# Re-planned last iterations of a software-pipelined macaron kernel, with the second FFN's hidden activations alternating between both halves of the `hs` buffer

A Trainium2 kernel in raw Bass, reviewed for correctness before it was run.

## The reference

~~~python
import numpy as np
import jax
import jax.numpy as jnp
def _softmax(x, axis=-1):
    return jax.nn.softmax(x, axis=axis)
def _gelu(x):
    return jax.nn.gelu(x, approximate=True)
def _silu(x):
    return jax.nn.silu(x)
def _sigmoid(x):
    return jax.nn.sigmoid(x)
def _layernorm(x, axis=-1, eps=1e-05):
    m = jnp.mean(x, axis=axis, keepdims=True)
    v = jnp.var(x, axis=axis, keepdims=True)
    return (x - m) / jnp.sqrt(v + eps)
def _scatter_add(tgt, idx, src, axis=0):
    return tgt.at[idx].add(src)
def _segment_sum(src, seg, n):
    return jax.ops.segment_sum(src, seg, n)
kernel_name = 'mk_macaron_d1_jaxref_r8_e6e42c'
def setup_inputs(seed: int=0):
    np.random.seed(seed)
    _w = jnp.asarray
    def _L0_attn_setup():
        import jax, jax.numpy as jnp
        import numpy as np
        H = 128
        D_IN = 256
        N = 16
        K = 4
        R = 128
        EPS = 1e-06
        def _rmsnorm(x, w):
            var = jnp.mean(jnp.square(x), axis=-1, keepdims=True)
            return x * jax.lax.rsqrt(var + EPS) * w
        def _selective_scan(x, dt, Bm, Cm, A_log, D_param):
            A = -jnp.exp(A_log)
            def step(h, inp):
                dt_t, B_t, C_t, x_t = inp
                dA = jnp.exp(dt_t[..., None] * A[None])
                h = dA * h + (dt_t * x_t)[..., None] * B_t[:, None, :]
                y = jnp.einsum('bdn,bn->bd', h, C_t)
                return (h, y)
            B_, L_, d = x.shape
            h0 = jnp.zeros((B_, d, A.shape[1]), jnp.float32)
            xs = (dt.swapaxes(0, 1), Bm.swapaxes(0, 1), Cm.swapaxes(0, 1), x.swapaxes(0, 1))
            _, ys = jax.lax.scan(step, h0, xs)
            return ys.swapaxes(0, 1) + D_param * x
        key = jax.random.key(seed)
        ks = jax.random.split(key, 12)
        B, L = (2, 256)
        s = lambda *sh: 1.0 / np.sqrt(sh[-1])
        inp = {'x': jax.random.normal(ks[0], (B, L, H), jnp.float32), 'norm_w': jnp.ones((H,), jnp.float32), 'in_proj_w': jax.random.normal(ks[1], (2 * D_IN, H), jnp.float32) * s(H), 'conv_w': jax.random.normal(ks[2], (D_IN, 1, K), jnp.float32) * s(K), 'conv_b': jnp.zeros((D_IN,), jnp.float32), 'x_proj_w': jax.random.normal(ks[3], (R + 2 * N, D_IN), jnp.float32) * s(D_IN), 'dt_proj_w': jax.random.normal(ks[4], (D_IN, R), jnp.float32) * D_IN ** (-0.5), 'dt_proj_b': jax.random.uniform(ks[5], (D_IN,), jnp.float32, 0.001, 0.1), 'A_log': jnp.log(jnp.broadcast_to(jnp.arange(1, N + 1, dtype=jnp.float32), (D_IN, N))), 'D_param': jnp.ones((D_IN,), jnp.float32), 'out_proj_w': jax.random.normal(ks[6], (H, D_IN), jnp.float32) * s(D_IN)}
        return inp
    _L0_attn_in = _L0_attn_setup()
    def _L0_ffn_setup():
        import jax, jax.numpy as jnp
        import numpy as np
        H = 128
        I = 128
        E = 8
        key = jax.random.key(seed)
        ks = jax.random.split(key, 8)
        s = 0.02
        x = jax.random.normal(ks[0], (4, 256, H), dtype=jnp.float32)
        Wg = jax.random.normal(ks[1], (H, E), dtype=jnp.float32) * s
        bg = jnp.zeros((E,), dtype=jnp.float32)
        W1 = jax.random.normal(ks[2], (E, H, I), dtype=jnp.float32) * s
        b1 = jnp.zeros((E, I), dtype=jnp.float32)
        W2 = jax.random.normal(ks[3], (E, I, H), dtype=jnp.float32) * s
        b2 = jnp.zeros((E, H), dtype=jnp.float32)
        return {'x': x, 'Wg': Wg, 'bg': bg, 'W1': W1, 'b1': b1, 'W2': W2, 'b2': b2}
    _L0_ffn_in = _L0_ffn_setup()
    _d = {'L0_attn_x': _L0_attn_in['x'], 'L0_attn_norm_w': _L0_attn_in['norm_w'], 'L0_attn_in_proj_w': _L0_attn_in['in_proj_w'], 'L0_attn_conv_w': _L0_attn_in['conv_w'], 'L0_attn_conv_b': _L0_attn_in['conv_b'], 'L0_attn_x_proj_w': _L0_attn_in['x_proj_w'], 'L0_attn_dt_proj_w': _L0_attn_in['dt_proj_w'], 'L0_attn_dt_proj_b': _L0_attn_in['dt_proj_b'], 'L0_attn_A_log': _L0_attn_in['A_log'], 'L0_attn_D_param': _L0_attn_in['D_param'], 'L0_attn_out_proj_w': _L0_attn_in['out_proj_w'], 'L0_ffn_Wg': _L0_ffn_in['Wg'], 'L0_ffn_bg': _L0_ffn_in['bg'], 'L0_ffn_W1': _L0_ffn_in['W1'], 'L0_ffn_b1': _L0_ffn_in['b1'], 'L0_ffn_W2': _L0_ffn_in['W2'], 'L0_ffn_b2': _L0_ffn_in['b2']}
    _x0 = _d['L0_attn_x']
    _d['L0_attn_x'] = jax.random.normal(jax.random.fold_in(jax.random.key(seed), 1), (32, 256, 128), dtype=_x0.dtype)
    del _x0
    return _d
def reference(L0_attn_x, L0_attn_norm_w, L0_attn_in_proj_w, L0_attn_conv_w, L0_attn_conv_b, L0_attn_x_proj_w, L0_attn_dt_proj_w, L0_attn_dt_proj_b, L0_attn_A_log, L0_attn_D_param, L0_attn_out_proj_w, L0_ffn_Wg, L0_ffn_bg, L0_ffn_W1, L0_ffn_b1, L0_ffn_W2, L0_ffn_b2):
    def _L0_attn_ref(x, norm_w, in_proj_w, conv_w, conv_b, x_proj_w, dt_proj_w, dt_proj_b, A_log, D_param, out_proj_w):
        import jax, jax.numpy as jnp
        import numpy as np
        H = 128
        D_IN = 256
        N = 16
        K = 4
        R = 128
        EPS = 1e-06
        def _rmsnorm(x, w):
            var = jnp.mean(jnp.square(x), axis=-1, keepdims=True)
            return x * jax.lax.rsqrt(var + EPS) * w
        def _selective_scan(x, dt, Bm, Cm, A_log, D_param):
            A = -jnp.exp(A_log)
            def step(h, inp):
                dt_t, B_t, C_t, x_t = inp
                dA = jnp.exp(dt_t[..., None] * A[None])
                h = dA * h + (dt_t * x_t)[..., None] * B_t[:, None, :]
                y = jnp.einsum('bdn,bn->bd', h, C_t)
                return (h, y)
            B_, L_, d = x.shape
            h0 = jnp.zeros((B_, d, A.shape[1]), jnp.float32)
            xs = (dt.swapaxes(0, 1), Bm.swapaxes(0, 1), Cm.swapaxes(0, 1), x.swapaxes(0, 1))
            _, ys = jax.lax.scan(step, h0, xs)
            return ys.swapaxes(0, 1) + D_param * x
        residual = x
        xn = _rmsnorm(x, norm_w)
        xz = xn @ in_proj_w.T
        x_path, z_path = jnp.split(xz, 2, axis=-1)
        xc = x_path.swapaxes(1, 2)
        xc = jax.lax.conv_general_dilated(xc, conv_w, window_strides=(1,), padding=[(K - 1, 0)], feature_group_count=D_IN, dimension_numbers=('NCH', 'OIH', 'NCH'))
        xc = xc + conv_b[None, :, None]
        x_path = jax.nn.silu(xc.swapaxes(1, 2))
        x_dbl = x_path @ x_proj_w.T
        dt_x, Bm, Cm = (x_dbl[..., :R], x_dbl[..., R:R + N], x_dbl[..., R + N:])
        dt = jax.nn.softplus(dt_x @ dt_proj_w.T + dt_proj_b)
        y = _selective_scan(x_path.astype(jnp.float32), dt.astype(jnp.float32), Bm.astype(jnp.float32), Cm.astype(jnp.float32), A_log.astype(jnp.float32), D_param.astype(jnp.float32))
        y = y.astype(x.dtype) * jax.nn.silu(z_path)
        return y @ out_proj_w.T + residual
    def _L0_ffn_ref(x, Wg, bg, W1, b1, W2, b2):
        import jax, jax.numpy as jnp
        import numpy as np
        H = 128
        I = 128
        E = 8
        B, S, Hd = x.shape
        xf = x.reshape(-1, Hd)
        logits = xf @ Wg + bg
        gates = jax.nn.softmax(logits, axis=-1)
        idx = jnp.argmax(gates, axis=-1)
        h = jax.nn.gelu(jnp.einsum('th,ehi->tei', xf, W1) + b1, approximate=False)
        y = jnp.einsum('tei,eih->teh', h, W2) + b2
        out = jnp.take_along_axis(y, idx[:, None, None], axis=1)[:, 0, :]
        return out.reshape(B, S, Hd)
    x = L0_attn_x
    x = x + 0.5 * _L0_ffn_ref(_layernorm(x, axis=-1), L0_ffn_Wg, L0_ffn_bg, L0_ffn_W1, L0_ffn_b1, L0_ffn_W2, L0_ffn_b2)
    x = x + _L0_attn_ref(_layernorm(x, axis=-1), L0_attn_norm_w, L0_attn_in_proj_w, L0_attn_conv_w, L0_attn_conv_b, L0_attn_x_proj_w, L0_attn_dt_proj_w, L0_attn_dt_proj_b, L0_attn_A_log, L0_attn_D_param, L0_attn_out_proj_w)
    x = x + 0.5 * _L0_ffn_ref(_layernorm(x, axis=-1), L0_ffn_Wg, L0_ffn_bg, L0_ffn_W1, L0_ffn_b1, L0_ffn_W2, L0_ffn_b2)
    return x
_drawn_inputs = setup_inputs
def setup_inputs(seed=0):
    import zlib
    import numpy as np
    out = dict(_drawn_inputs(seed))
    spreads = {'L0_attn_norm_w': (1.0, 0.2),
     'L0_attn_conv_b': (0.0, 0.1),
     'L0_attn_D_param': (1.0, 0.2),
     'L0_ffn_bg': (0.0, 0.1),
     'L0_ffn_b1': (0.0, 0.8),
     'L0_ffn_b2': (0.0, 0.1)}
    factors = {'L0_attn_dt_proj_b': 8.0, 'L0_ffn_W1': 2.864}
    for name, (base, spread) in spreads.items():
        noise = np.random.default_rng([zlib.crc32(name.encode()), seed]).standard_normal(out[name].shape)
        drawn = base * np.exp(spread * noise) if base else spread * noise
        out[name] = jnp.asarray(drawn.astype(out[name].dtype))
    for name, factor in factors.items():
        out[name] = (out[name] * factor).astype(out[name].dtype)
    return out
~~~

## The kernel before

This version passed the check below.

Parts that the change does not touch are left out, as marked.

~~~python
from contextlib import ExitStack
import concourse.bass as bass
import numpy as np
from concourse import mybir
F32 = mybir.dt.float32
BF16 = mybir.dt.bfloat16
ALU = mybir.AluOpType
ACT = mybir.ActivationFunctionType
AX_X = mybir.AxisListType.X
P = 128
H = 128
L = 256
NTOK = 32 * L
CH = 2 * L
NB = CH // L
J = CH // P
NCH = NTOK // CH
DI = 256
HF = DI // P
N = 16
K = 4
R = 128
E = 8
BIG = 1.0e30
LN_EPS, RMS_EPS = 1e-5, 1e-6
NQ, GG, D32 = 4, 4, 32
SLOTS = 16
UN = 2 * SLOTS
FAR, A_TOP = 1.0e36, -1.0e-30
XR = 8
HR = 8
NA = 3
LEAD_X = 1
LEAD_P = 3
EXP_LN = "natural_log_exp_and_others"
FIRST, LAST = -4, NCH
LN_OFF = {0: 3, 1: -1}
BANK = {"ln_f1": 0, "z0": 0, "bc": 0, "dt0": 0, "gate_f2": 0, "ln_p": 0, "x0": 0,
        "gate_f1": 1, "z1": 1, "dt1": 1, "oh_f1": 1, "ln_f2": 1, "oh_f2": 1, "x1": 1, "out": None}
OFF = {"ln_f1": 3, "gate_f1": 3, "oh_f1": 3, "ln_p": 2, "x1": 2, "x0": 2, "z0": 1, "z1": 1, "bc": 1, "dt1": 1, "dt0": 1,
       "out": -1, "ln_f2": -1, "gate_f2": -1, "oh_f2": -1}
class Plan:
    def __init__(self, stages=(), w1=(), direct=(), w2=(), act=None, dve=None, pool=None, sp=None):
        self.pe_at = {name: (slot, k) for name, slot, k in stages}
        self.g_seq = [name for name, *_ in sorted(stages, key=lambda use: use[1:])]
        self.w1_order = sorted((s, k, w, e, off) for w, e, s, k, _, _, off in w1)
        self.w1_takes = sorted((s, k, w, e, off) for w, e, _, _, s, k, off in w1)
        self.direct, self.w2 = direct, w2
        self.act, self.dve, self.pool, self.sp = act or {}, dve or {}, pool or {}, sp or {}
    def w1_units(self, s, k):
        return [(w, e, off) for at, j, w, e, off in self.w1_order if (at, j) == (s, k)]
    def w1_copies(self, s, k):
        return [(w, e, off) for at, j, w, e, off in self.w1_takes if (at, j) == (s, k)]
    def direct_units(self, s, k):
        return [(w, e, off) for w, e, at, j, _, off in self.direct if (at, j) == (s, k)]
    def direct_gelus(self, s):
        return [(w, e, off) for w, e, _, _, at, off in self.direct if at == s]
    def w2_units(self, s, k):
        return [(w, e, off) for w, e, at, j, off in self.w2 if (at, j) == (s, k)]
def experts(*places):
    return list(zip(range(E), places))
STEADY = Plan(
    stages=[("ln_f1", 0, 0), ("gate_f1", 0, 2), ("z0", 1, 0), ("z1", 1, 2), ("out", 2, 2), ("bc", 4, 1), ("dt1", 5, 0),
            ("dt0", 5, 1), ("oh_f1", 5, 1), ("ln_f2", 9, 0), ("gate_f2", 10, 1), ("oh_f2", 12, 0), ("ln_p", 13, 0),
            ("x1", 14, 0), ("x0", 14, 1)],
    w1=[*[(0, e, *at, 3) for e, at in experts((8, 0, 8, 0), (9, 0, 9, 0), (10, 0, 10, 0), (10, 2, 10, 3), (10, 3, 10, 3),
                                              (11, 1, 11, 0), (12, 0, 12, 0), (12, 2, 13, 0))],
        *[(1, e, *at) for e, at in experts((14, 1, 14, 0, -1), (15, 0, 15, 0, -1), (15, 1, 15, 1, -1), (15, 3, 15, 3, -1),
                                           (1, 0, 0, 2, -2), (2, 0, 2, 1, -2), (3, 0, 3, 0, -2), (4, 1, 4, 1, -2))]],
    w2=[*[(0, e, s, 1, 2) for e, s in experts(5, 6, 7, 7, 8, 8, 9, 9)],
        *[(1, e, *at) for e, at in experts((13, 0, -2), (14, 1, -2), (15, 1, -2), (15, 2, -2), (0, 1, -3), (0, 1, -3),
                                           (1, 1, -3), (2, 1, -3))]],
    act={"silu": 3.0, "bc": 4.0, "dt1": 5.0, "dt0": 5.5, "soft": 6.0, "gelu_f2": [(10.5, -2)], "ln_f2": 9.5, "ln_p": 13.0,
         "taps": 14.0, "gelu_f1": 15.5},
    dve={"gate_f1": 1.25, "gated1": 1.25, "y_f2": [(3.5, -3)], "out": 3.25, "stats_f2": 4.0, "oh_f1": 7.0, "gated0": 9.5,
         "y_f1": 10.0, "stats_p": 10.5, "gate_f2": 11.0, "stats_f1": 12.0, "oh_f2": 12.0, "tap01": 15.0, "tap2": 15.5},
    pool={"root_f2": 5.5, "norm_f2": 6.0, "dt": 7.0, "dtx": 7.5, "root_p": 11.0, "norm_p": 11.0, "res_p": 12.5,
          "root_f1": 12.5, "norm_f1": 13.0},
    sp={"x_out": [(5, -3)], "x_in": 5, "bc": 5, "b0": 8, "dt": 8, "b1": 10, "c0": 10, "b2": 12, "c1": 12, "b3": 14,
        "dtx1": 14, "c2": 14, "dt1": 15, "c3": 15})
FILL = {
    -4: Plan(dve={"stats_f1": 0}, pool={"root_f1": 0, "norm_f1": 1}),
    -3: Plan(
        stages=[("ln_f1", 0, 0), ("gate_f1", 0, 1), ("oh_f1", 1, 0)],
        direct=[(0, e, 2 + e, 1, 2 + e, 3) for e in range(E)],
        w2=[(0, e, 4 + e, 2, 3) for e in range(E)],
        act={"ln_f1": 0}, dve={"gate_f1": 0, "oh_f1": 1, "stats_f1": 2}, pool={"root_f1": 0, "norm_f1": 1},
        sp={"x_in": 0}),
    -2: Plan(
        stages=[("ln_f1", 0, 0), ("gate_f1", 0, 1), ("oh_f1", 1, 0), ("ln_p", 6, 0), ("x1", 7, 0), ("x0", 7, 1)],
        direct=[(0, e, *at, 3) for e, at in experts((2, 1, 2), (3, 1, 3), (4, 1, 4), (5, 1, 5), (6, 1, 7), (8, 1, 8),
                                                    (9, 1, 9), (10, 1, 10))],
        act={"ln_f1": 0, "ln_p": 6, "taps": 7.5},
        dve={"gate_f1": 0, "y_f1": 1, "stats_p": 1.5, "oh_f1": 2, "stats_f1": 3, "tap01": 8, "tap2": 8.5},
        pool={"root_p": 1, "norm_p": 1.5, "res_p": 1.5, "root_f1": 5, "norm_f1": 6}, sp={"x_in": 0}),
    -1: Plan(
        stages=[("z1", 0, 0), ("z0", 0, 1), ("bc", 2, 0), ("dt1", 3, 0), ("dt0", 3, 1), ("ln_f1", 4, 0), ("gate_f1", 5, 0),
                ("oh_f1", 6, 0), ("ln_p", 10, 0), ("x1", 11, 0), ("x0", 11, 1)],
        w1=[(0, e, 7 + e, 1, 7 + e, 0, 3) for e in range(E)],
        w2=[(0, e, s, 1, 2) for e, s in experts(1, 1, 4, 4, 4, 5, 5, 5)],
        act={"silu": 0, "bc": 2, "dt1": 3, "dt0": 3, "soft": 3.5, "ln_f1": 4.5, "ln_p": 10.5, "taps": 11.5, "gelu_f1": 15.5},
        dve={"gate_f1": 5, "y_f1": 6, "stats_p": 6.5, "oh_f1": 7, "stats_f1": 8, "tap01": 12, "tap2": 12.5},
        pool={"dt": 4, "dtx": 4.5, "root_p": 6.5, "norm_p": 7, "res_p": 7, "root_f1": 9, "norm_f1": 10},
        sp={"x_in": 0, "bc": 2, "b0": 3, "b1": 3, "c0": 3, "b2": 4, "c1": 4, "b3": 5, "c2": 5, "c3": 5, "dt": 6, "dtx1": 7,
            "dt1": 7}),
}
FINAL = Plan(
    stages=[("out", 2, 2), ("ln_f2", 6, 0), ("gate_f2", 7, 0), ("oh_f2", 8, 0)],
    w1=[*[(1, 4 + k, *at, -2) for k, at in enumerate([(1, 0, 0, 2), (2, 0, 2, 0), (2, 1, 2, 2), (3, 0, 3, 0)])],
        *[(1, e, *at, -1) for e, at in experts((9, 0, 9, 1), (9, 2, 10, 1), (10, 2, 11, 1), (11, 2, 12, 1), (12, 2, 13, 1),
                                               (13, 2, 14, 0), (14, 1, 14, 2), (15, 1, 15, 0))]],
    w2=[*[(1, e, s, 1, -3) for e, s in zip(range(4, E), (0, 0, 1, 2))],
        *[(1, e, s, 1, -2) for e, s in experts(5, 6, 6, 7, 7, 8, 8, 9)]],
    act={"gelu_f2": [(3.5, -2), (15.5, -1)], "ln_f2": 6.0},
    dve={"gated1": 1.5, "out": 3.25, "y_f2": [(3.5, -3), (10.5, -2)], "stats_f2": 4.0, "gate_f2": 8.0, "oh_f2": 9.0,
         "gated0": 9.5},
    pool={"root_f2": 5.0, "norm_f2": 5.5}, sp={"x_out": [(5, -3), (12, -2)]})
DRAIN = Plan(
    stages=[("out", 1, 0), ("ln_f2", 4, 0), ("gate_f2", 5, 0), ("oh_f2", 6, 0)],
    direct=[(1, e, 7 + e, 1, 7 + e, -1) for e in range(E)],
    w2=[(1, 0, 0, 1, -2), (1, 1, 0, 1, -2), *[(1, e, 1, 1, -2) for e in range(2, E)],
        *[(1, e, 9 + e, 2, -1) for e in range(6)], (1, 6, 15, 1, -1), (1, 7, 15, 1, -1)],
    act={"ln_f2": 4.5},
    dve={"gated1": 0.5, "out": 1.5, "stats_f2": 2, "y_f2": [(3, -2), (15.5, -1)], "gate_f2": 5, "oh_f2": 6.5},
    pool={"root_f2": 2, "norm_f2": 2.5}, sp={"x_out": [(4, -2), (15, -1)]})
def plan_of(i):
    return {**FILL, NCH - 1: FINAL, NCH: DRAIN}.get(i, STEADY)
DIRECT = [(0, 0), (0, 1), (1, NCH - 1)]
RB = 1 + NA
IN_PY = [(0, 4), (0, 6)]
EARLY = {(15, 0): 2, (5, 1): 14}
EARLY_B = {2: (6, 7)}
D_AT = {(8, 1): 0, (10, 3): 1}
POOL_C = (1, 2, 5, 9, 14)
NP = len(POOL_C)
NV = UN - 2 * NP
def has(i, off):
    return 0 <= i + off < NCH
def g_uses(i, name):
    n = sum(BANK[use] == BANK[name] and has(k, OFF[use]) for k in range(FIRST, i) for use in plan_of(k).g_seq)
    seq = plan_of(i).g_seq
    return n + sum(BANK[use] == BANK[name] and has(i, OFF[use]) for use in seq[:seq.index(name)])
def in_py(plan, w, e):
    return plan is STEADY and (w, e) in IN_PY
def w1_uses(i, w, e, off):
    def count(k, order):
        return sum(has(k, off) and not in_py(plan_of(k), v, u) for *_, v, u, off in order)
    order = plan_of(i).w1_order
    at = [unit[2:] for unit in order].index((w, e, off))
    return sum(count(k, plan_of(k).w1_order) for k in range(FIRST, i)) + count(i, order[:at])
def direct_no(w, chunk, e):
    return E * DIRECT.index((w, chunk)) + e
def on_pool(s):
    return sum(m in POOL_C for m in range(s))
def on_dve(u):
    return sum(m // 2 not in POOL_C for m in range(u))
def place(s):
    return s // 8, s % 8 // 2, s % 2
class Iteration:
    def __init__(self, i0):
        self.i0 = i0
        self.plan = plan_of(i0)
    def has(self, off):
        return has(self.i0, off)
    def wait(self, eng, sem, off, each, k):
        n = each * (self.i0 + off) + k
        if n > 0:
            eng.wait_ge(sem, n)
    def wait_full(self, eng, g_full, name):
        eng.wait_ge(g_full[BANK[name]], g_uses(self.i0, name) + 1)
    def wait_read(self, eng, g_free, name):
        eng.wait_ge(g_free[BANK[name]], g_uses(self.i0, name) + 1)
    def wait_free(self, eng, g_free, name):
        n = g_uses(self.i0, name)
        if n > 0:
# ... lines 176 to 190 left out
def macaron_kernel(nc, x, winT, wx, wxT, wdtT, woT, norm_w, conv_w, conv_b, dt_b, a_log, d_param,
                   wg, bg, w1, b1, w2, b2, ident, rank, diag, block, bc_dram, out):
    dt_dram = nc.dram_tensor("dt_rows", (2, D32, HF, GG, CH), F32, kind="Internal").ap()
    dtx_dram = nc.dram_tensor("dtx_rows", (2, D32, HF, GG, CH), F32, kind="Internal").ap()
    with ExitStack() as ctx:
        def sb(name, shape, dt=F32):
            return ctx.enter_context(nc.sbuf_tensor(name, shape, dt))
        def psum(name, shape):
            return ctx.enter_context(nc.psum_tensor(name, shape, F32))
        def sem(name):
            return ctx.enter_context(nc.semaphore(name))
        X = sb("X", [P, XR * J, H])
# ... lines 203 to 211 left out
        A = sb("A", [P, HF, GG, NQ])
        D = sb("D", [P, HF])
# ... lines 214 to 217 left out
        W1 = sb("W1", [P, E, P])
        W2 = sb("W2", [P, E, H])
        b_part = sb("b_part", [3 * E, 2, P], BF16)
        Lm = sb("Lm", [3 * E, E, P], BF16)
# ... lines 222 to 239 left out
        ohT = sb("ohT", [3 * E, 2, 2, CH], BF16)
        hs = sb("hs", [P, 2, E, CH])
        xrT = sb("xrT", [P, CH])
        xs = sb("xs", [P, 2, HF, NB, L])
        zs = sb("zs", [P, 2, HF, CH])
        sp = sb("sp", [P, HF, CH])
        dt = sb("dt", [P, HF, NB, L])
        dtx = sb("dtx", [P, HF, CH])
# ... lines 248 to 260 left out
        G = [psum(f"G{b}", [P, CH]) for b in range(2)]
        PH = psum("PH", [P, CH])
        PY = psum("PY", [P, CH])
        Y = psum("Y", [P, CH])
        dA = [psum(f"dA{k}", [P, CH]) for k in range(NA)]
        Gb = [g[:, :].bitcast(BF16) for g in G]
        id_in = sem("id_in")
# ... lines 268 to 278 left out
        direct_full = sem("direct_full")
        direct_done = sem("direct_done")
        x_in = sem("x_in")
        x_out = sem("x_out")
        g_full = [sem(f"g{b}_full") for b in range(2)]
        g_free = [sem(f"g{b}_free") for b in range(2)]
# ... lines 285 to 292 left out
        ph_full = sem("ph_full")
        ph_free = sem("ph_free")
        py_full = sem("py_full")
        py_free = sem("py_free")
# ... lines 297 to 336 left out
        N_ZERO = 4
        N_MASK = 6
        N_SET = 4
        blk = ctx.enter_context(nc.Block())
        @blk.sync
        def _(sp_):
# ... lines 343 to 348 left out
            for dst, src in mask_parts:
                sp_.dma_start(dst, src).then_inc(mask_in, 16)
            sp_.dma_start(W1[:, :, :], w1.rearrange("e h i -> h e i")).then_inc(w1_in, 16)
            sp_.dma_start(W2[:, :, :], w2.rearrange("e i h -> i e h")).then_inc(w2_in, 16)
            for dst, src in rest:
                sp_.dma_start(dst, src).then_inc(rest_in, 16)
            def load_x(it):
                dst, src = X[:, it.tiles(4), :], xd[:, J * (it.i0 + 4):J * (it.i0 + 5), :]
                it.wait(sp_, x_out, 4 - XR, 16, 16)
                it.wait(sp_, x_in, 4, 16, 0)
                sp_.dma_start(dst, src).then_inc(x_in, 16)
            def store_x(it, off):
                dst, src = od[:, J * (it.i0 + off):J * (it.i0 + off + 1), :], X[:, it.tiles(off), :]
                it.wait(sp_, y_added[1], off, 1, 1)
                sp_.dma_start(dst, src).then_inc(x_out, 16)
            def store_bc(it):
                it.wait_read(sp_, g_free, "bc")
                sp_.dma_start(bc_dram[(it.i0 + 1) % 2], bcT[:, :]).then_inc(bc_stored, 16)
            def fetch_b(it, q):
# ... lines 368 to 398 left out
            def body(it):
                at = it.plan.sp
                for s in range(SLOTS):
                    for t, off in at.get("x_out", ()):
                        if t == s and it.has(off):
                            store_x(it, off)
                    if s == at.get("x_in") and it.has(4):
                        load_x(it)
                    if not it.has(1):
                        continue
                    if s == at.get("bc"):
                        store_bc(it)
                    if s == at.get("b0"):
# ... lines 412 to 421 left out
                    if s == at.get("dtx1"):
                        fetch_dtx(it, 1)
                    if s == at.get("dt1"):
                        fetch_dt(it, 1)
                    if s == at.get("c3"):
                        fetch_c(it, 3)
            schedule(body)
            sp_.wait_ge(x_out, 16 * NCH)
            sp_.wait_ge(bc_stored, 16 * NCH)
        @blk.tensor
        def _(pe):
            d_bank = [PH, *dA]
            def transposes(it, name, src):
                b = BANK[name]
                it.wait_free(pe, g_free, name)
                for j in range(J):
                    last = nc.tensor.transpose(G[b][:, P * j:P * (j + 1)], src(j), Id[:, :])
                last.then_inc(g_full[b], 1)
            def product(it, name, rows, terms):
                b = BANK[name]
                it.wait_free(pe, g_free, name)
                for k, (lhsT, rhs) in enumerate(terms):
                    last = nc.tensor.matmul(G[b][0:rows, :], lhsT, rhs, start=k == 0, stop=k == len(terms) - 1)
                last.then_inc(g_full[b], 1)
            def first_product(it, w, e, off):
                if not it.has(off):
                    return
                if e == 0:
                    made = it if off == LN_OFF[w] else it.before()
                    made.wait_read(pe, g_free, f"oh_f{w + 1}")
                if (w, e, it.i0 + off) == (0, 0, batched[0]):
                    pe.wait_ge(direct_done, E * batched[0])
                if in_py(it.plan, w, e):
                    it.wait(pe, y_added[0], off - 1, 1, 1)
                    it.wait(pe, py_free, 0, len(IN_PY), IN_PY.index((w, e)))
                    bank, full = PY, py_full
                else:
                    it.wait_unit(pe, ph_free, w, e, off, 0)
                    bank, full = PH, ph_full
                nc.tensor.matmul(bank[:, :], Lm[:, e, :], ohT[:, w, (it.i0 + off) % 2, :], start=True, stop=False)
                nc.tensor.matmul(bank[:, :], W1[:, e, :], xnT[:, w, :], start=False, stop=True).then_inc(full, 1)
            def direct_product(it, w, e, off):
                n = direct_no(w, it.i0 + off, e)
                if e == 0:
                    it.wait_read(pe, g_free, f"oh_f{w + 1}")
                if e == 0 and w == 1:
                    it.before().wait_unit(pe, ph_free, 1, E - 1, -1, 1)
                if n >= RB:
                    pe.wait_ge(direct_done, n - RB + 1)
                bank = d_bank[n % RB]
                nc.tensor.matmul(bank[:, :], Lm[:, e, :], ohT[:, w, (it.i0 + off) % 2, :], start=True, stop=False)
                nc.tensor.matmul(bank[:, :], W1[:, e, :], xnT[:, w, :], start=False, stop=True).then_inc(direct_full, 1)
            def second_product(it, w, e, off):
                if not it.has(off):
                    return
                if e == 0:
                    if w == 0:
                        it.wait(pe, y_added[1], -3, 1, 1) if it.has(-3) else it.wait(pe, y_added[0], off - 1, 1, 1)
                    else:
                        it.wait(pe, y_added[0], 2, 1, 1) if it.has(2) else it.wait(pe, y_added[1], off - 1, 1, 1)
                        if it.has(3):
                            it.wait(pe, py_free, 0, len(IN_PY), len(IN_PY))
                if (w, it.i0 + off) in DIRECT:
                    pe.wait_ge(direct_done, direct_no(w, it.i0 + off, e) + 1)
                else:
                    it.wait(pe, gelu[w], off - batched[w], 2, e // 4 + 1)
                for j in range(J):
                    if e == 0:
                        nc.tensor.matmul(PY[:, P * j:P * (j + 1)], ohT[:, w, (it.i0 + off) % 2, P * j:P * (j + 1)],
                                         b_part[:, 1, :], start=j == 0, stop=False)
                    last = nc.tensor.matmul(PY[:, P * j:P * (j + 1)], hs[:, w, e, P * j:P * (j + 1)], W2[:, e, :],
                                            start=False, stop=e == E - 1 and j == J - 1)
                last.then_inc(w2_done[w], 1)
            def sum_states(it, off, k):
                h, q, _ = place(2 * k)
                if k == 0:
                    it.wait(pe, out_read, off - 1, 1, 1)
                it.wait(pe, prod, off, NV, on_dve(4 * k + 4))
                it.wait(pe, prod_p, off, NP, on_pool(2 * k + 2))
                for g in range(GG):
                    last = nc.tensor.matmul(Y[D32 * g:D32 * (g + 1), :], Sel[:, :], hb[:, (2 * k + g // 2) % HR, g % 2],
                                            start=k == 0, stop=q == NQ - 1)
                last.then_inc(summed, 1)
            def combine():
                pe.wait_ge(rest_in, 16 * len(rest))
                for k in range(HF):
                    last = nc.tensor.matmul(Y[:, DI * k:DI * (k + 1)], Wx[:, P * k:P * (k + 1)], Wdt,
                                            start=True, stop=True)
                last.then_inc(combined, 1)
            def skip_term(it, h):
                if h == 1:
                    it.wait(pe, gated, 0, HF, 1)
                nc.tensor.matmul(Y[:, :], Dd[:, h, :], xs[:, it.i0 % 2, h].rearrange("p b l -> p (b l)"),
                                 start=h == 1, stop=False)
            def stages(it, s, at):
                def now(name):
                    return it.plan.pe_at.get(name) == (s, at) and it.has(OFF[name])
                for h in range(HF):
                    if now(f"x{h}"):
                        if h == 1:
                            it.wait_read(pe, g_free, "ln_p")
                        product(it, f"x{h}", P, [(Win[:, P * h:P * (h + 1)], xrT[:, :])])
                    if now(f"z{h}"):
                        product(it, f"z{h}", P, [(Wz[:, h, :], xrT[:, :])])
                if now("out"):
                    it.wait(pe, gated, -1, HF, HF)
                    for j in range(J):
                        for h in range(HF):
                            last = nc.tensor.matmul(Y[:, P * j:P * (j + 1)], y2[:, h, P * j:P * (j + 1)],
                                                    Wo[:, h, :], start=h == 0, stop=h == HF - 1)
                    last.then_inc(out_made, 1)
                xsc = xs[:, (it.i0 + 1) % 2].rearrange("p h b l -> p h (b l)")
                if now("bc"):
                    it.wait(pe, silu_x, 1, 1, 1)
                    product(it, "bc", 2 * N, [(Wbc[:, h, :], xsc[:, h, :]) for h in range(HF)])
                for h in range(HF):
                    if now(f"dt{h}"):
                        product(it, f"dt{h}", P, [(Wxdt[:, k, P * h:P * (h + 1)], xsc[:, k, :]) for k in range(HF)])
                for w in range(2):
# ... lines 541 to 543 left out
                    if now(f"gate_f{w + 1}"):
# ... lines 545 to 548 left out
                        for j in range(J):
                            last = nc.tensor.matmul(G[b][:, E * j:E * (j + 1)], xnT[:, w, P * j:P * (j + 1)],
                                                    Wg[:, :], start=True, stop=True)
                        last.then_inc(g_full[b], 1)
                    if now(f"oh_f{w + 1}"):
# ... lines 554 to 557 left out
                        for j in range(J):
                            last = nc.tensor.transpose(Gb[b][0:3 * E, P * j:P * (j + 1)],
                                                       oh[:, w, j].rearrange("p r e -> p (r e)"), Idb[:, :])
                        last.then_inc(g_full[b], 1)
                if now("ln_p"):
                    it.wait(pe, xr_ready, 2, 1, 1)
                    transposes(it, "ln_p", lambda j: xr[:, j, :])
            def body(it):
                if it.i0 == -3:
# ... lines 567 to 570 left out
                for s in range(SLOTS):
# ... lines 572 to 580 left out
                    if (it.i0, s) == (-2, 11):
                        combine()
                    stages(it, s, 0)
                    for unit in it.plan.w1_units(s, 0):
                        first_product(it, *unit)
                    for unit in it.plan.w2_units(s, 0):
                        second_product(it, *unit)
                    stages(it, s, 1)
                    if s == 0 and it.has(-1):
                        sum_states(it, -1, 7)
                    if s % 2 == 1 and s > 1 and it.has(0):
                        sum_states(it, 0, (s - 3) // 2)
                    for k in (1, 2, 3):
                        if (s, k) in D_AT and it.has(0):
                            skip_term(it, D_AT[s, k])
                        for unit in it.plan.w1_units(s, k):
                            first_product(it, *unit)
                        for unit in it.plan.direct_units(s, k):
                            direct_product(it, *unit)
                        for unit in it.plan.w2_units(s, k):
                            second_product(it, *unit)
                    stages(it, s, 2)
            schedule(body)
        @blk.scalar
        def _(act):
            def copy_out(it, name, dst, rows=P):
                b = BANK[name]
                it.wait_full(act, g_full, name)
                nc.scalar.copy(dst, G[b][0:rows, :]).then_inc(g_free[b], 1)
            def take_first(it, w, e, off):
                if not it.has(off):
                    return
                it.wait(act, w2_done[w], off - 1, E, e + 1)
                if in_py(it.plan, w, e):
                    it.wait(act, py_full, 0, len(IN_PY), IN_PY.index((w, e)) + 1)
                    nc.scalar.copy(hs[:, w, e, :], PY[:, :]).then_inc(py_free, 1)
                else:
                    it.wait_unit(act, ph_full, w, e, off, 1)
                    nc.scalar.copy(hs[:, w, e, :], PH[:, :]).then_inc(ph_free, 1)
            def take_units(it, s, k):
                for unit in it.plan.w1_copies(s, k):
                    take_first(it, *unit)
            def take_direct(it, w, e, off):
                n = direct_no(w, it.i0 + off, e)
                it.wait(act, w2_done[w], off - 1, E, e + 1)
                act.wait_ge(direct_full, n + 1)
                nc.scalar.activation(hs[:, w, e, :], [PH, *dA][n % RB][:, :], ACT.Gelu).then_inc(direct_done, 1)
            def gelus(it, w, s, off):
                if it.has(off):
                    it.wait_unit(act, ph_free, w, E - 1, off, 1)
                    if w == 0 and it.plan is STEADY:
                        it.wait(act, py_free, 0, len(IN_PY), len(IN_PY))
                for k in range(2):
                    if it.has(off):
                        a = hs[:, w, 4 * k:4 * (k + 1)].rearrange("p e t -> p (e t)")
                        nc.scalar.activation(a, a, ACT.Gelu).then_inc(gelu[w], 1)
                    if k == 0:
                        take_units(it, s, 3)
                        if w == 0 and it.has(off + 1) and it.next().plan is STEADY:
                            copy_out(it.next(), "ln_f1", xnT[:, 0, :])
                if it.has(off) and (it.plan, off) != (FINAL, -1):
                    nc.scalar.preload_act_table_set(EXP_LN)
            def make_decay(it, off, u):
                s = u // 2
                h, q, m = place(s)
                g = 2 * m + u % 2
                if s % 8 == 0 and u % 2 == 0:
                    it.wait(act, dt_in[h], off, 16, 16)
                last = [v for v in range(u) if v % NA == u % NA]
                if last:
                    back, v = 0, last[-1]
                else:
                    back, v = 1, [v for v in range(UN) if v % NA == u % NA][-1]
                if v // 2 in POOL_C:
                    it.wait(act, scan, off - back, UN, v + 1)
                else:
                    it.wait(act, prod, off - back, NV, on_dve(v + 1))
                nc.scalar.activation(dA[u % NA][:, :], dt_rep[:, h, g, :], ACT.Exp,
                                     scale=A[:, h, g, q:q + 1]).then_inc(decay, 1)
            def x_silu(it, c):
                it.wait(act, conv, 1, 2 * (K - 1), 2 * (K - 1))
                nc.scalar.activation(xs[:, c], xs[:, c], ACT.Silu).then_inc(silu_x, 1)
            def stages(it, t):
                c = (it.i0 + 1) % 2
                at = it.plan.act
                for w in range(2):
                    if t == at.get(f"ln_f{w + 1}") and it.has(LN_OFF[w]):
                        copy_out(it, f"ln_f{w + 1}", xnT[:, w, :])
                if t == at.get("ln_p") and it.has(2):
                    copy_out(it, "ln_p", xrT[:, :])
                if t == at.get("taps") and it.has(2):
                    it.wait(act, summed, 0, 8, 5)
# ... lines 673 to 678 left out
                if t == at.get("silu") and it.has(1):
                    it.wait(act, gated, -1, HF, HF)
                    x_silu(it, c)
                    for h in range(HF) if it.i0 >= 0 else (1, 0):
                        it.wait_full(act, g_full, f"z{h}")
                        b = BANK[f"z{h}"]
                        nc.scalar.activation(zs[:, c, h, :], G[b][:, :], ACT.Silu).then_inc(g_free[b], 1)
                    nc.scalar.preload_act_table_set(EXP_LN)
                if t == at.get("bc") and it.has(1):
                    it.wait(act, bc_stored, 1, 16, 0)
                    copy_out(it, "bc", bcT[:, :], 2 * N)
                for h in (1, 0):
                    if t != at.get(f"dt{h}") or not it.has(1):
                        continue
                    b = BANK[f"dt{h}"]
                    it.wait(act, dt_stored[h], 1, 16, 0)
                    it.wait_full(act, g_full, f"dt{h}")
                    nc.scalar.activation(dt[:, h].rearrange("p b l -> p (b l)"), G[b][:, :], ACT.Relu,
                                         bias=Bdt[:, h:h + 1])
                    nc.scalar.activation(sp[:, h, :], G[b][:, :], ACT.Abs, bias=Bdt[:, h:h + 1]) \
                        .then_inc(g_free[b], 1)
                if t == at.get("soft") and it.has(1):
                    it.wait_read(act, g_free, "dt0")
                    nc.scalar.activation(sp[:, :, :], sp[:, :, :], ACT.Exp, scale=-1.0).then_inc(soft, 1)
                    it.wait(act, soft, 1, 2, 1)
                    nc.scalar.activation(sp[:, :, :], sp[:, :, :], ACT.Ln, bias=1.0).then_inc(soft, 1)
                    if it.i0 == -1:
                        nc.scalar.activation(A[:, :, :, :], A[:, :, :, :], ACT.Exp).then_inc(a_exp, 1)
                for when, off in at.get("gelu_f2", ()):
                    if t == when:
                        gelus(it, 1, int(t), off)
                if t == at.get("gelu_f1"):
                    gelus(it, 0, int(t), 3)
            def body(it):
                for s in range(SLOTS):
                    if (it.i0, s) == (-2, 7):
                        act.wait_ge(rest_in, 16 * len(rest))
                    if (it.i0, s) == (-2, 11):
                        act.wait_ge(combined, 1)
                        nc.scalar.copy(Wxdt[:, :, :].rearrange("p k m -> p (k m)"), Y[:, :]).then_inc(combined, 1)
                    if (it.i0, s) == (-1, SLOTS - 1):
                        act.wait_ge(a_made, 1)
                        act.wait_ge(direct_done, E * batched[0])
                    stages(it, s)
                    for unit in it.plan.direct_gelus(s):
                        take_direct(it, *unit)
                    off, t = (s + LEAD_X) // SLOTS, (s + LEAD_X) % SLOTS
# ... lines 726 to 732 left out
                    for k in range(2):
                        if k:
                            stages(it, s + 0.5)
                        if (s, k) in EARLY and it.has(off):
                            make_decay(it, off, EARLY[s, k])
            schedule(body)
        @blk.vector
        def _(dve):
# ... lines 741 to 842 left out
            def one_hot_out(it, w):
                name = f"oh_f{w + 1}"
                b = BANK[name]
                it.wait(dve, w2_done[w], LN_OFF[w] - 2, E, 1)
                it.wait_full(dve, g_full, name)
                nc.vector.tensor_copy(ohT[:, w, (it.i0 + LN_OFF[w]) % 2, :], Gb[b][0:3 * E, 0:CH]) \
# ... lines 849 to 852 left out
            def gate_out(it, off, h):
                it.wait(dve, summed, off, 8, 4 * h + 4)
                nc.vector.tensor_tensor(y2[:, h, :], Y[:, :], zs[:, (it.i0 + off) % 2, h, :], ALU.mult) \
                    .then_inc(gated, 1)
            def stages(it, t):
                at = it.plan.dve
                if t == at.get("gated1") and it.has(-1):
# ... lines 860 to 862 left out
                for when, off in at.get("y_f2", ()):
                    if t == when and it.has(off):
                        it.wait(dve, w2_done[1], off, E, E)
                        add_to_x(X[:, it.tiles(off), :], PY, 0.5, y_added[1])
                if t == at.get("y_f1") and it.has(2):
                    it.wait(dve, w2_done[0], 2, E, E)
                    add_to_x(X[:, it.tiles(2), :], PY, 0.5, y_added[0])
                if t == at.get("gate_f1") and it.has(3):
# ... lines 871 to 912 left out
        def _(pool):
# ... lines 914 to 947 left out
            def normalize_p(it, off):
                it.wait(pool, rooted[2], off, 1, 1)
                if it.has(off - 1):
                    it.before().wait_read(pool, g_free, "ln_p")
                for j in range(J):
                    last = nc.gpsimd.tensor_scalar(xr[:, j:j + 1, :], X[:, it.tiles(off, j, 1), :], neg[:, 2, j:j + 1],
# ... lines 954 to 970 left out
            def product_c(it, off, s):
# ... lines 972 to 974 left out
                nc.gpsimd.tensor_tensor(hb[:, s % HR], hb[:, s % HR], cs[:, q, None, :].broadcast_to([P, 2, CH]),
                                        ALU.mult).then_inc(prod_p, 1)
            def stages(it, t):
                d = dt[:, :].rearrange("p h b l -> p h (b l)")
                at = it.plan.pool
# ... lines 980 to 993 left out
                if t == at.get("dt") and it.has(1):
                    it.wait(pool, soft, 1, 2, 2)
                    nc.gpsimd.tensor_tensor(d, d, sp[:, :, :], ALU.add).then_inc(dt_sum, 1)
                if t == at.get("dtx") and it.has(1):
                    it.wait(pool, dt_sum, 1, 1, 1)
# ... lines 999 to 1017 left out
def kernel(**inputs):
# ... lines 1019 to 1025 left out
    rank = np.tile(np.arange(E, 0, -1, dtype=np.float32), (P, J))
# ... lines 1027 to 1032 left out
    arrays = {
# ... lines 1034 to 1040 left out
        "wg": flat(v["L0_ffn_Wg"]), "bg": flat(np.tile(v["L0_ffn_bg"], (P, J))),
# ... lines 1042 to 1048 left out
    args = [nc.dram_tensor(f"in_{k}", a.shape, mybir.dt.from_np(a.dtype), kind="ExternalInput").ap()
            for k, a in arrays.items()]
    out = nc.dram_tensor("out_0", (NTOK, H), F32, kind="ExternalOutput").ap()
    bc_dram = nc.dram_tensor("bc_rows", (2, 2 * N, CH), F32, kind="Internal").ap()
# ... lines 1053 to 1056 left out
~~~

## The change

The change shortens the tail of the pipeline. Once the first FFN has no chunks left, its half of `hs` is idle, so the second FFN's last four chunks alternate between the two halves and no longer lag by the steady schedule. Iterations 13 to 16 get their own plans, those of 13 to 15 built by `tail(...)`, which move the norm, gate, first products and gelu of each of chunks 12 to 14 into one iteration and its second products into the next. `hs_of` names the half that a chunk uses, and `hs_before` names the use that must be finished before that half is overwritten.

~~~diff
--- before.py
+++ after.py
@@ -44,9 +44,9 @@
         self.pe_at = {name: (slot, k) for name, slot, k in stages}
         self.g_seq = [name for name, *_ in sorted(stages, key=lambda use: use[1:])]
         self.w1_order = sorted((s, k, w, e, off) for w, e, s, k, _, _, off in w1)
         self.w1_takes = sorted((s, k, w, e, off) for w, e, _, _, s, k, off in w1)
-        self.direct, self.w2 = direct, w2
+        self.w1, self.direct, self.w2 = w1, direct, w2
         self.act, self.dve, self.pool, self.sp = act or {}, dve or {}, pool or {}, sp or {}
     def w1_units(self, s, k):
         return [(w, e, off) for at, j, w, e, off in self.w1_order if (at, j) == (s, k)]
     def w1_copies(self, s, k):
@@ -103,29 +103,40 @@
         pool={"dt": 4, "dtx": 4.5, "root_p": 6.5, "norm_p": 7, "res_p": 7, "root_f1": 9, "norm_f1": 10},
         sp={"x_in": 0, "bc": 2, "b0": 3, "b1": 3, "c0": 3, "b2": 4, "c1": 4, "b3": 5, "c2": 5, "c3": 5, "dt": 6, "dtx1": 7,
             "dt1": 7}),
 }
-FINAL = Plan(
-    stages=[("out", 2, 2), ("ln_f2", 6, 0), ("gate_f2", 7, 0), ("oh_f2", 8, 0)],
-    w1=[*[(1, 4 + k, *at, -2) for k, at in enumerate([(1, 0, 0, 2), (2, 0, 2, 0), (2, 1, 2, 2), (3, 0, 3, 0)])],
-        *[(1, e, *at, -1) for e, at in experts((9, 0, 9, 1), (9, 2, 10, 1), (10, 2, 11, 1), (11, 2, 12, 1), (12, 2, 13, 1),
-                                               (13, 2, 14, 0), (14, 1, 14, 2), (15, 1, 15, 0))]],
-    w2=[*[(1, e, s, 1, -3) for e, s in zip(range(4, E), (0, 0, 1, 2))],
-        *[(1, e, s, 1, -2) for e, s in experts(5, 6, 6, 7, 7, 8, 8, 9)]],
-    act={"gelu_f2": [(3.5, -2), (15.5, -1)], "ln_f2": 6.0},
-    dve={"gated1": 1.5, "out": 3.25, "y_f2": [(3.5, -3), (10.5, -2)], "stats_f2": 4.0, "gate_f2": 8.0, "oh_f2": 9.0,
-         "gated0": 9.5},
-    pool={"root_f2": 5.0, "norm_f2": 5.5}, sp={"x_out": [(5, -3), (12, -2)]})
-DRAIN = Plan(
-    stages=[("out", 1, 0), ("ln_f2", 4, 0), ("gate_f2", 5, 0), ("oh_f2", 6, 0)],
-    direct=[(1, e, 7 + e, 1, 7 + e, -1) for e in range(E)],
-    w2=[(1, 0, 0, 1, -2), (1, 1, 0, 1, -2), *[(1, e, 1, 1, -2) for e in range(2, E)],
-        *[(1, e, 9 + e, 2, -1) for e in range(6)], (1, 6, 15, 1, -1), (1, 7, 15, 1, -1)],
-    act={"ln_f2": 4.5},
-    dve={"gated1": 0.5, "out": 1.5, "stats_f2": 2, "y_f2": [(3, -2), (15.5, -1)], "gate_f2": 5, "oh_f2": 6.5},
-    pool={"root_f2": 2, "norm_f2": 2.5}, sp={"x_out": [(4, -2), (15, -1)]})
+def tail(**parts):
+    plan = dict(
+        stages=[("z0", 1, 0), ("z1", 1, 2), ("out", 2, 2), ("bc", 4, 1), ("dt1", 5, 0), ("dt0", 5, 1), ("ln_f2", 7, 0),
+                ("gate_f2", 7, 2), ("oh_f2", 9, 0), ("ln_p", 13, 0), ("x1", 14, 0), ("x0", 14, 1)],
+        w1=[(1, e, *at, -1) for e, at in experts((10, 0, 11, 0), (10, 2, 11, 2), (11, 2, 12, 0), (12, 0, 12, 2), (13, 2, 14, 0),
+                                                 (14, 1, 14, 2), (14, 3, 15, 0), (15, 0, 15, 1))],
+        act={**STEADY.act, "ln_f2": 7.0, "gelu_f2": [(15.5, -1)]},
+        dve={**STEADY.dve, "gate_f2": 8.5, "oh_f2": 9.5},
+        pool={**STEADY.pool, "root_f2": 5.0, "norm_f2": 5.5}, sp=STEADY.sp)
+    for name, part in parts.items():
+        plan[name] = {**plan[name], **part} if isinstance(part, dict) else [*plan.get(name, []), *part]
+    return Plan(**plan)
+FINAL = tail(w2=[(1, e, s, 1, -2) for e, s in experts(1, 1, 2, 2, 3, 3, 4, 4)], dve={"y_f2": [(5.0, -2)]},
+             sp={"x_out": [(7, -2)]})
+TAIL = {
+    NCH - 3: tail(w1=[u for u in STEADY.w1 if u[0] == 1 and u[-1] == -2], w2=STEADY.w2,
+                  act={"gelu_f2": [(10.5, -2), (15.5, -1)]}),
+    NCH - 2: tail(w2=[*[(1, e, s, 1, -3) for e, s in zip(range(4, E), (0, 0, 1, 2))],
+                      *[(1, e, s, 1, -2) for e, s in experts(5, 6, 6, 7, 7, 8, 8, 9)]],
+                  dve={"y_f2": [(3.5, -3), (10.0, -2)]}, sp={"x_out": [(5, -3), (12, -2)]}),
+    NCH - 1: FINAL,
+    NCH: Plan(
+        stages=[("out", 1, 0), ("ln_f2", 4, 0), ("gate_f2", 5, 0), ("oh_f2", 6, 0)],
+        direct=[(1, e, 7 + e, 1, 7 + e, -1) for e in range(E)],
+        w2=[*[(1, e, s, 1, -2) for e, s in experts(0, 0, 1, 1, 1, 4, 5, 6)],
+            *[(1, e, 9 + e, 2, -1) for e in range(6)], (1, 6, 15, 1, -1), (1, 7, 15, 1, -1)],
+        act={"ln_f2": 4.5},
+        dve={"gated1": 0.5, "out": 1.5, "stats_f2": 2, "gate_f2": 5, "oh_f2": 6.5, "y_f2": [(7, -2), (15.5, -1)]},
+        pool={"root_f2": 2, "norm_f2": 2.5}, sp={"x_out": [(8, -2), (15, -1)]}),
+}
 def plan_of(i):
-    return {**FILL, NCH - 1: FINAL, NCH: DRAIN}.get(i, STEADY)
+    return {**FILL, **TAIL}.get(i, STEADY)
 DIRECT = [(0, 0), (0, 1), (1, NCH - 1)]
 RB = 1 + NA
 IN_PY = [(0, 4), (0, 6)]
 EARLY = {(15, 0): 2, (5, 1): 14}
@@ -147,8 +158,14 @@
         return sum(has(k, off) and not in_py(plan_of(k), v, u) for *_, v, u, off in order)
     order = plan_of(i).w1_order
     at = [unit[2:] for unit in order].index((w, e, off))
     return sum(count(k, plan_of(k).w1_order) for k in range(FIRST, i)) + count(i, order[:at])
+def hs_of(w, chunk):
+    return 0 if w == 0 or (chunk >= NCH - 4 and chunk % 2 == 0) else 1
+def hs_before(w, chunk):
+    if w == 0 or chunk < NCH - 4:
+        return w, chunk - 1
+    return (0, NCH - 1) if chunk == NCH - 4 else (1, chunk - 2)
 def direct_no(w, chunk, e):
     return E * DIRECT.index((w, chunk)) + e
 def on_pool(s):
     return sum(m in POOL_C for m in range(s))
@@ -488,9 +505,9 @@
                 for j in range(J):
                     if e == 0:
                         nc.tensor.matmul(PY[:, P * j:P * (j + 1)], ohT[:, w, (it.i0 + off) % 2, P * j:P * (j + 1)],
                                          b_part[:, 1, :], start=j == 0, stop=False)
-                    last = nc.tensor.matmul(PY[:, P * j:P * (j + 1)], hs[:, w, e, P * j:P * (j + 1)], W2[:, e, :],
+                    last = nc.tensor.matmul(PY[:, P * j:P * (j + 1)], hs[:, hs_of(w, it.i0 + off), e, P * j:P * (j + 1)], W2[:, e, :],
                                             start=False, stop=e == E - 1 and j == J - 1)
                 last.then_inc(w2_done[w], 1)
             def sum_states(it, off, k):
                 h, q, _ = place(2 * k)
@@ -606,34 +623,38 @@
             def copy_out(it, name, dst, rows=P):
                 b = BANK[name]
                 it.wait_full(act, g_full, name)
                 nc.scalar.copy(dst, G[b][0:rows, :]).then_inc(g_free[b], 1)
+            def hs_free(w, chunk, e):
+                v, c = hs_before(w, chunk)
+                if c >= 0:
+                    act.wait_ge(w2_done[v], E * c + e + 1)
             def take_first(it, w, e, off):
                 if not it.has(off):
                     return
-                it.wait(act, w2_done[w], off - 1, E, e + 1)
+                hs_free(w, it.i0 + off, e)
                 if in_py(it.plan, w, e):
                     it.wait(act, py_full, 0, len(IN_PY), IN_PY.index((w, e)) + 1)
-                    nc.scalar.copy(hs[:, w, e, :], PY[:, :]).then_inc(py_free, 1)
+                    nc.scalar.copy(hs[:, hs_of(w, it.i0 + off), e, :], PY[:, :]).then_inc(py_free, 1)
                 else:
                     it.wait_unit(act, ph_full, w, e, off, 1)
-                    nc.scalar.copy(hs[:, w, e, :], PH[:, :]).then_inc(ph_free, 1)
+                    nc.scalar.copy(hs[:, hs_of(w, it.i0 + off), e, :], PH[:, :]).then_inc(ph_free, 1)
             def take_units(it, s, k):
                 for unit in it.plan.w1_copies(s, k):
                     take_first(it, *unit)
             def take_direct(it, w, e, off):
                 n = direct_no(w, it.i0 + off, e)
-                it.wait(act, w2_done[w], off - 1, E, e + 1)
+                hs_free(w, it.i0 + off, e)
                 act.wait_ge(direct_full, n + 1)
-                nc.scalar.activation(hs[:, w, e, :], [PH, *dA][n % RB][:, :], ACT.Gelu).then_inc(direct_done, 1)
+                nc.scalar.activation(hs[:, hs_of(w, it.i0 + off), e, :], [PH, *dA][n % RB][:, :], ACT.Gelu).then_inc(direct_done, 1)
             def gelus(it, w, s, off):
                 if it.has(off):
                     it.wait_unit(act, ph_free, w, E - 1, off, 1)
                     if w == 0 and it.plan is STEADY:
                         it.wait(act, py_free, 0, len(IN_PY), len(IN_PY))
                 for k in range(2):
                     if it.has(off):
-                        a = hs[:, w, 4 * k:4 * (k + 1)].rearrange("p e t -> p (e t)")
+                        a = hs[:, hs_of(w, it.i0 + off), 4 * k:4 * (k + 1)].rearrange("p e t -> p (e t)")
                         nc.scalar.activation(a, a, ACT.Gelu).then_inc(gelu[w], 1)
                     if k == 0:
                         take_units(it, s, 3)
                         if w == 0 and it.has(off + 1) and it.next().plan is STEADY:
~~~

## The check

The check is the build for the chip, then a run in the instruction-level simulator with its race detector on. The run must end, and the outputs must be finite and agree with the reference within bounds. The ways it can end:

A. it passes
B. a data race: two accesses to the same memory (SBUF, PSUM or DRAM) that nothing orders, a PSUM bank conflict among them
C. a semaphore race: a wait that different increments can meet, or an increment or clear that is not ordered with a wait and can change what the wait sees
D. deadlock or hang: instructions wait on each other for ever, whether the build finds the cycle, the simulator stops, or the run times out
E. NaN or inf turns up in an output or on the way
F. wrong values: finite, but they differ from the reference by more than the check allows
G. a read of memory that was never written or still holds another tile's data, or an access out of bounds
H. the build refuses the kernel: no space, an operand or instruction that the hardware rules do not allow, or a check of the builder such as low-precision accumulation
I. the chip stops the program with an error

## The review, before the run

NCH is 16, so the new plans cover iterations 13 to 16.

**`hs` reuse.** `hs_of` puts second-FFN chunks 12 and 14 in half 0 and chunks 13 and 15 in half 1.
- Chunk 12 follows first-FFN chunk 15. `hs_before` gives `(0, 15)`, so the copy waits for `w2_done[0] >= 120+e+1`. Those products run in iteration 13 at slots 5–9, and the copies start at slot 11.
- Chunk 13 waits on chunk 11, whose experts 4–7 finish in iteration 14, slots 0–2.
- Chunk 14 waits on chunk 12 (iteration 14, slots 5–9). Chunk 15 waits on chunk 13 (iteration 15, slots 1–4).
- Earlier chunks resolve to `chunk - 1`, the same count as the old wait.
- The copy, the gelu, the direct gelu and the second product all index with `hs_of`.

**Coverage by chunk.**
- First products: chunk 11 gets e0–3 in 12 and e4–7 in 13. Chunks 12, 13 and 14 run in 13, 14 and 15. Chunk 15 is direct in 16.
- Gelus: 11 and 12 in iteration 13, 13 in 14, 14 in 15. The PE count `2*c + e//4 + 1` therefore stays in chunk order.
- Second products: 10 (end) and 11 (start) in 13, 11 (end) and 12 in 14, 13 in 15, 14 and 15 in 16.
- `y_f2` and `x_out` each appear once per chunk. `tail` replaces keys inside a dict, so `FINAL` does not keep the steady `(5, -3)`.

**PY.** In 13, chunk 11 waits for `y_added[0] >= 16`. In 14, 15 and 16, `has(2)` is false and the wait becomes `y_added[1] >= 12`, `13`, then `14`, with 15 for chunk 15's direct unit. Each is the preceding tenant's add. `IN_PY` is dead because `has(3)` is false from 13 on.

**PH.** PE order and copy order agree: e0..e7 at (10,0)…(15,0) against (11,0)…(15,1). `w1_uses` counts through `plan_of`, so the thresholds follow the new plans.

**G banks.** The tail sequence is z0, z1, bc, dt1, dt0, ln_f2, gate_f2, oh_f2, ln_p, x1, x0. No two share a `(slot, k)`, so `g_seq` equals the issue order. Unavailable uses are excluded by `has`.

**`ohT` parity.** `one_hot_out` waits for the first second product of chunk−2. For chunks 12–15 that has run by iteration 12, 13, 14 and 15 respectively. It implies that all first products of that chunk are done, since its gelu waits for e7's copy.

**Stalls.**
- Pool norm at 5.5 feeds PE (7,0), ACT 7.0, PE (7,2), DVE 8.5, PE (9,0), DVE 9.5, PE (10,0). This chain only moves forward.
- PE e1 at (10,2) waits for ACT (11,0). Apart from chunk 11's gelu in iteration 13, whose last copy is at (4,1), ACT needs only decays there, and those depend on DVE scans and products that do not need PE past slot 9. `skip_term(1)` at (10,3) is delayed but not blocked.
- In 16, `y_f2` at 7 follows e7 at (6,1), and chunk 15's e0 at (9,2) follows that.

**Steady keys in iteration 15.** Apart from `gelu_f1`, the visible branches for chunks past the last one test `has(1)`, `has(2)`, `has(3)` or `has(4)`. `gelu_f1` falls through with `take_units(it, 15, 3)`, which is empty, so nothing is copied twice. `FINAL` is the same object in `TAIL`, so the preload test still matches.

**Numerics and space.** The arithmetic, shapes and allocations are unchanged. The `start` flags on PY are untouched.

**Least trusted place.** The e7 copy at (15,1) must run before `gelus` at 15.5, which waits for it on the same engine. The copy loop is in omitted lines, but those lines stand before the loop that calls `stages(it, s + 0.5)`, so the order holds. In iteration 15 the decay offset has no chunk left at slot 15. If k=1 copies were guarded by `it.has(off)`, e7 would never be copied and ACT would hang. The other guards sit on the decay itself (`(s, k) in EARLY and it.has(off)`), so an unguarded copy is likelier.

Chances: A 0.87, B 0.03, C 0.01, D 0.05, E 0.005, F 0.02, G 0.005, H 0.005, I 0.005.

Forecast: A

## The result

The version passed the check. It also gave the right result on a Trainium2 chip.

## An earlier try

An earlier version of this change deadlocked:

~~~text
DeadlockException: Deadlock detected!
simulate(): machine quiescent with 13 timeline(s) still parked — deadlock:
  core 0 I-10983: parked on SemWait { wait: SyncWait { sync_type: semaphore, id: 175, ant_name: Some("decay"), wait_mode: sem_ge_imm, wait_value: Some(445), wait_reg: None }, receive_overhead_ns: 11 }
  core 0 I-13068: parked on SemWait { wait: SyncWait { sync_type: semaphore, id: 180, ant_name: Some("summed"), wait_mode: sem_ge_imm, wait_value: Some(110), wait_reg: None }, receive_overhead_ns: 35 }
  core 0 I-13070: parked on DeviceAcquire { device: Engine { engine: Pool, component: WAIT_STAGE }, role: OTHER, parts: DeviceParts { mask: 65535, mode: 0 } }
  core 0 I-4604: parked on DeviceAcquire { device: Engine { engine: PE, component: WAIT_STAGE }, role: OTHER, parts: DeviceParts { mask: 65535, mode: 0 } }
  core 0 I-4604: parked on SemWait { wait: SyncWait { sync_type: semaphore, id: 139, ant_name: Some("ph_free"), wait_mode: sem_ge_imm, wait_value: Some(186), wait_reg: None }, receive_overhead_ns: 29 }
  core 0 I-4605: parked on DeviceAcquire { device: Engine { engine: PE, component: WAIT_STAGE }, role: OTHER, parts: DeviceParts { mask: 65535, mode: 0 } }
[cut]
~~~

From that version to this one:

~~~diff
--- before.py
+++ after.py
@@ -102,20 +102,20 @@
         dve={"gate_f1": 5, "y_f1": 6, "stats_p": 6.5, "oh_f1": 7, "stats_f1": 8, "tap01": 12, "tap2": 12.5},
         pool={"dt": 4, "dtx": 4.5, "root_p": 6.5, "norm_p": 7, "res_p": 7, "root_f1": 9, "norm_f1": 10},
         sp={"x_in": 0, "bc": 2, "b0": 3, "b1": 3, "c0": 3, "b2": 4, "c1": 4, "b3": 5, "c2": 5, "c3": 5, "dt": 6, "dtx1": 7,
             "dt1": 7}),
 }
 def tail(**parts):
     plan = dict(
         stages=[("z0", 1, 0), ("z1", 1, 2), ("out", 2, 2), ("bc", 4, 1), ("dt1", 5, 0), ("dt0", 5, 1), ("ln_f2", 7, 0),
                 ("gate_f2", 7, 2), ("oh_f2", 9, 0), ("ln_p", 13, 0), ("x1", 14, 0), ("x0", 14, 1)],
-        w1=[(1, e, *at, -1) for e, at in experts((10, 0, 11, 0), (10, 2, 11, 2), (11, 2, 12, 0), (12, 0, 13, 0), (12, 2, 13, 2),
-                                                 (13, 2, 14, 0), (14, 1, 15, 0), (15, 0, 15, 1))],
+        w1=[(1, e, *at, -1) for e, at in experts((10, 0, 11, 0), (10, 2, 11, 2), (11, 2, 12, 0), (12, 0, 12, 2), (13, 2, 14, 0),
+                                                 (14, 1, 14, 2), (14, 3, 15, 0), (15, 0, 15, 1))],
         act={**STEADY.act, "ln_f2": 7.0, "gelu_f2": [(15.5, -1)]},
         dve={**STEADY.dve, "gate_f2": 8.5, "oh_f2": 9.5},
         pool={**STEADY.pool, "root_f2": 5.0, "norm_f2": 5.5}, sp=STEADY.sp)
     for name, part in parts.items():
         plan[name] = {**plan[name], **part} if isinstance(part, dict) else [*plan.get(name, []), *part]
     return Plan(**plan)
 FINAL = tail(w2=[(1, e, s, 1, -2) for e, s in experts(1, 1, 2, 2, 3, 3, 4, 4)], dve={"y_f2": [(5.0, -2)]},
              sp={"x_out": [(7, -2)]})
 TAIL = {
~~~

## Which parts matter

Each of these was run through the same check:

- the change without its part at lines 613 to 619 (from `it.wait(act, w2_done[w], off - 1, E, e + 1)`) of the kernel before: deadlocked ("DeadlockException: Deadlock detected! / simulate(): machine quiescent with 17 timeline(s) still parked — deadlock: /   core 0 I-10963: parked on SemWait { wait: SyncWait { sync_type: semaphore, id: 175, ant_name: Some("decay"), wait_mode: sem_ge_imm, wait_value: Some(441), wait_reg: None }, receive_overhead_ns: 11 }")
- the change without its part at lines 625 to 635 (from `it.wait(act, w2_done[w], off - 1, E, e + 1)`) of the kernel before: failed with a data race ("RaceCondition: Single-core race (core 0) / WRITE(hs) without proper synchronization with prior op READ(hs) which is PE instruction #2591, but this WRITE is only synchronized with PE instructions through #2586. / Prior Instruction I-4654 :  PE Matmult wait:S[gelu_f2]>=23 out=[dt.float32@PY_set:[[512, 128], [1, 128]]] in=[dt.float32@W2_set+256:[[1024, 128], [1, 128]], dt.float32@hs_set+5120:[[8192, 128], [1, 128]]] start_tensor_calc=False stop_tensor_calc=False tile_size=(128, 128) tile_position=(0, 0) ")

## Why

The tail schedule holds because, in the hand-overs traced below, no ACT copy that frees PH stands behind a wait for PE work that follows the blocked product. It also holds because every user of `hs` moved to the new half together.

**PH hand-over, iteration 13.** PH is one bank, so the product of expert e+1 waits until ACT has copied expert e: `it.wait_unit(pe, ph_free, w, e, off, 0)`. PH uses counted by `ph_free` before chunk 12 are:
- 8 in iteration -1
- 6 in iteration 0
- 10 in iteration 1
- 14 in each of iterations 2 to 12
- 4 for chunk 11's e4–e7 in iteration 13

That is 182, so chunk 12's e4 is preceded by 186 such uses.

The earlier try parked PE on `ph_free` with `wait_value: Some(186)`. There, e4 was issued at PE (12,2) and e3 was copied at ACT (13,0).
- On PE, (12,2) precedes `("ln_p", 13, 0)`.
- On ACT, `stages(it, s)` for slot 13 precedes any copy of that slot. It contains `copy_out(it, "ln_p", xrT[:, :])`, live because `has(2)` gives chunk 15.

So PE's e4 waited for ACT's e3 copy. That copy stood behind ACT's `ln_p` copy, which needed PE's `ln_p` transposes, which stood behind e4.

The other printed waits agree. `decay` 445 is 32·13+29, the 29th decay of iteration 13. With `LEAD_X = 1` ACT makes it in slot 13, after that stage. `summed` 110 is 8·13+6, the sum that PE issues in slot 13.

The passing version copies e3 at ACT (12,2) and issues e4 at PE (13,2). ACT then frees PH before it reaches `ln_p`, and PE emits `ln_p` before it can block on e4. Later pairs hold too. Expert e5 at PE (14,1) needs the copy at ACT (14,0), which stands behind `taps`, while `x1` and `x0` are issued before e5. Expert e6 at PE (14,3) needs ACT (14,2), and e7 at PE (15,0) needs ACT (15,0).

**Freeing `hs`.** `hs_before` makes chunk 12 wait for `w2_done[0]`, from first-FFN products in slots 5–9, before copies that begin at slot 11.

With the old `take_first`, chunk 12's e0 copy at ACT (11,0) waits for `w2_done[1] >= 89`, which is chunk 11's e0. That product is at PE (13,0), behind e1 at PE (10,2), and e1 waits for the e0 copy. That run deadlocked, and its `decay` 441 is 32·13+25, the first decay of ACT slot 11, so the numbers fit this cycle.

**The same half everywhere.** With the old index in `gelus`, chunk 12's in-place Gelu goes to half 1, while chunk 11 may still be read there. The detector named a read of `hs_set+5120` behind `gelu_f2` at 23. The offset is half 1, expert 2 (4096 + 2·512), and 23 is 2·11+1, so the reader is chunk 11's expert 2. The writer is not printed in full. The Gelu at ACT 15.5 of iteration 13 fits, because it waits only for its own chunk's copies.

**Not settled.** Both left-out parts removed a wait and an index together, so neither alone was tested: not run. The rewritten iterations 14 to 16 were not varied alone, and the old direct path for chunk 15 was not reached separately: not run. ACT's own entry is not visible in the cut deadlock report, and the bodies of `wait_unit` and ACT's copy loop are left out. ACT's position rests on the `decay` counts. Nothing shown measures speed.

## On a chip

This version also gave the right result on a Trainium2 chip, so the simulator's pass did not hide an error that showed in that run. The Trainium skill's PSUM page says the hardware neither arbitrates nor stalls when two engines touch one bank and quadrant at once, so the order between engines on PH and PY rests on their semaphores. How often the chip run was repeated, and whether the tail is faster there, rests on nothing shown.

## The review in hindsight

The forecast was right. The steps that decided it were the `hs_before` walk by chunk and the check that "The copy, the gelu, the direct gelu and the second product all index with `hs_of`." The runs with a part left out bear on both, though each run removed a wait and an index together: the deadlock fits the old wait and the race fits the old index.

There is one real flaw. Under PH the review says "PE order and copy order agree: e0..e7 at (10,0)…(15,0) against (11,0)…(15,1)." The earlier, deadlocking placement has that same order, so the step does not separate the two. Of the PH hand-overs, the stall paragraph traced only e1 at (10,2). It never set e4 at PE (13,2) against e3's copy at ACT (12,2), with the `ln_p` pair at slot 13 on both engines, which is where the earlier try closed its cycle. The printed plan, `STEADY.act` and `stages(it, s)` were enough for that check.

The place named as least trusted, the e7 copy at (15,1), was not where the earlier try closed its cycle.

## What to carry to other kernels

When moving units in a hand-written multi-engine schedule, agreement of producer and consumer order is not enough. For each hand-over of a single bank, find where the freeing copy stands on its engine, list every wait that engine must pass first, and check that none is fed by work behind the blocked producer. When a buffer's user is moved to another half, change the free-wait and the index at every access, in-place operations included. Here one left-out set of these ended in a deadlock and another in a race.
